# A change to a kernel

A Trainium2 kernel in raw Bass. Each change is traced through the code before it is run; then its result is given, and at the end why.

## The inputs

From the reference program:

~~~python
kernel_name = 'mk_early_fusion_d2_tok_img512_r4_6f2d3e'
~~~

The reference program's inputs, by name, type and shape:

~~~text
x: float32 [32, 1, 128, 128]
txt: float32 [32, 77, 128]
L0_tok_W1_w: float32 [128, 256]
L0_tok_W1_b: float32 [128]
L0_tok_W1_sw: float32 [128, 256]
L0_tok_W1_sb: float32 [128]
L0_tok_W2_w: float32 [128, 256]
L0_tok_W2_b: float32 [128]
L0_tok_W2_sw: float32 [128, 256]
L0_tok_W2_sb: float32 [128]
L0_tok_W3_w: float32 [128, 128]
L0_tok_W3_b: float32 [128]
L0_tok_eps_in1: float32 [256]
L0_tok_eps_out1: float32 [128]
L0_tok_eps_in2: float32 [256]
L0_tok_eps_out2: float32 [128]
L0_attn_w_qkv: float32 [384, 128]
L0_attn_w_proj: float32 [128, 128]
L0_attn_b_proj: float32 [128]
L0_ffn_gfc1_w: float32 [128, 128]
L0_ffn_gfc1_b: float32 [128]
L0_ffn_gfc2_w: float32 [8, 128]
L0_ffn_gfc2_b: float32 [8]
L0_ffn_W1: float32 [512, 128]
L0_ffn_b1: float32 [512]
L0_ffn_W2: float32 [128, 512]
L0_ffn_b2: float32 [128]
L0_ffn_ln_g: float32 [128]
L0_ffn_ln_b: float32 [128]
L0_ffn_tv_W1: float32 [8, 512, 128]
L0_ffn_tv_b1: float32 [8, 512]
L0_ffn_tv_W2: float32 [8, 128, 512]
L0_ffn_tv_b2: float32 [8, 128]
L0_ffn_tv_ln_g: float32 [8, 128]
L0_ffn_tv_ln_b: float32 [8, 128]
L1_attn_Wq: float32 [128, 128]
L1_attn_bq: float32 [128]
L1_attn_Wk: float32 [128, 128]
L1_attn_bk: float32 [128]
L1_attn_Wv: float32 [128, 128]
L1_attn_bv: float32 [128]
L1_attn_Wp: float32 [128, 128]
L1_attn_bp: float32 [128]
L1_ffn_gate_w: float32 [8, 128]
L1_ffn_biases: float32 [8]
L1_ffn_w1: float32 [8, 128, 256]
L1_ffn_w3: float32 [8, 128, 256]
L1_ffn_w2: float32 [8, 256, 128]
L1_ffn_sw1: float32 [128, 256]
L1_ffn_sw3: float32 [128, 256]
L1_ffn_sw2: float32 [256, 128]
~~~

## The kernel

This version passes the check below. Parts that the changes do not touch are left out, as marked.

~~~python
from contextlib import ExitStack
import concourse.bass as bass
from concourse import mybir
P = 128
B, NP_, NT, D = 32, 64, 77, 128
N = NP_ + NT
T = B * N
NTAIL = N - P
CH = 376
NCH = T // CH
SUB = 94
NSUB = CH // SUB
H, HD = 8, 16
KC = 40
HT = H * NTAIL
E = 8
F = 512
HID = 256
FW = F + 5
# ... lines 20 to 25 left out
AX = mybir.AxisListType.X
# ... lines 27 to 46 left out
def is_known(u):
    return isinstance(u, int)
def reuse(eng, sem, u, depth):
    if is_known(u):
        if u >= depth:
            eng.wait_ge(sem, u - depth + 1)
    else:
        eng.wait_ge(sem, u - depth + 1)
def reuse3(eng, sem, u):
    if not is_known(u) or u >= 2:
        eng.wait_ge(sem, u * 3 - 3)
def run_steps(eng, units, lag, body, head):
    total = units + lag
    rounds = (units - head) // 2
    for t in range(head):
        body(t, t % 2)
    with eng.Fori(0, rounds) as i:
        for r in range(2):
            body(i * 2 + (head + r), r)
    for t in range(head + 2 * rounds, total):
        body(t, t % 2)
def live(t, k, units):
    return not is_known(t) or 0 <= t - k < units
def early_fusion(nc, x, txt, tok, attn0, ffn, attn1, moe, const, out, stop=99):
    with ExitStack() as ctx:
        def sb(name, shape, dt=F32, scope=None):
            return (scope or ctx).enter_context(nc.sbuf_tensor(name, shape, dt))
        sems = {}
        def S(name):
            if name not in sems:
                sems[name] = ctx.enter_context(nc.semaphore(name))
            return sems[name]
        ps = [ctx.enter_context(nc.psum_tensor(f"ps{i}", [P, 512], F32)) for i in range(2)]
        ps3a = ctx.enter_context(nc.psum_tensor("ps3a", [P, 3, 512], F32))
        ps3b = ctx.enter_context(nc.psum_tensor("ps3b", [P, 3, 512], F32))
        bank = [ps[0][:, :], ps[1][:, :]] + [ps3a[:, i, :] for i in range(3)] + [ps3b[:, i, :] for i in range(3)]
        hT = sb("hT", [P, T])
        xn = sb("xn", [P, T])
# ... lines 85 to 87 left out
        pq = sb("pq", [P, 2, P])
        small = sb("small", [P, 64])
        early = ctx.enter_context(ExitStack())
        arena = sb("arena", [P, B * FW + B * F], scope=early)
        def C(name, rows=P):
            a, n = CONST[name]
            return cst[0:rows, a:a + n]
        def V(name, rows=P):
            return vec[0:rows, VEC[name]:VEC[name] + 1]
        def W(name):
            return wT[:, SLOT[name], :]
# ... lines 99 to 104 left out
        ident = C("ident")
# ... lines 106 to 117 left out
        tvln = sb("tvln", [P, 2, E], scope=early)
        used[0] = 0
        a_u = take(2 * N).rearrange("p (k n) -> p k n", k=2)
        a_x = take(2 * N).rearrange("p (k n) -> p k n", k=2)
        a_v = take(2 * 2 * P).rearrange("p (k m n) -> p k m n", k=2, m=2)
        a_e = take(2 * 2 * N).rearrange("p (k m n) -> p k m n", k=2, m=2)
        a_t = take(2 * 2 * N).rearrange("p (k m n) -> p k m n", k=2, m=2)
        a_m = take(2 * 6).rearrange("p (k m) -> p k m", k=2)
# ... lines 126 to 138 stand in the diff
        wparts = sb("wparts", [P, 2, 3 * (E + 1) * HID], F32R)
        ln_late = sb("ln_late", [P, 4, CH])
        middle = ctx.enter_context(ExitStack())
        wraw_e = sb("wraw_e", [P, 3 * (E + 1) * HID], scope=middle)
# ... lines 143 to 146 left out
        arena = sb("arena1", [P, 13000], scope=middle)
        used[0] = 0
        b_x = take(2 * N).rearrange("p (k n) -> p k n", k=2)
        b_xt = take(2 * HT).rearrange("p (k n) -> p k n", k=2)
        b_ek = take(2 * HT).rearrange("p (k n) -> p k n", k=2)
        b_q = take(2 * N).rearrange("p (k n) -> p k n", k=2)
        b_k = take(2 * N).rearrange("p (k n) -> p k n", k=2)
        b_km = take(2 * H * N).rearrange("p (k h n) -> p k h n", k=2, h=H)
        b_qm = take(2 * HT).rearrange("p (k h n) -> p k h n", k=2, h=H)
        b_v = take(2 * H * P).rearrange("p (k h n) -> p k h n", k=2, h=H)
        b_vt = take(2 * P).rearrange("p (k n) -> p k n", k=2)
        b_nm = take(2 * 9).rearrange("p (k h) -> p k h", k=2)
        b_s = take(2 * 9).rearrange("p (k h) -> p k h", k=2)
        b_r = take(2 * 9).rearrange("p (k h) -> p k h", k=2)
        b_e = take(2 * 9 * N).rearrange("p (k h n) -> p k h n", k=2, h=9)
        b_tt = take(2 * HT).rearrange("p (k n) -> p k n", k=2)
        b_et = take(2 * H * N).rearrange("p (k h n) -> p k h n", k=2, h=H)
        b_ett = take(2 * N).rearrange("p (k n) -> p k n", k=2)
        b_o = take(2 * N).rearrange("p (k n) -> p k n", k=2)
# ... lines 166 to 190 left out
        def chunk(buf, c, n=CH):
            return buf[:, bass.ds(c * n, n)]
        def sample(buf, b):
            return buf[:, bass.ds(b * N, N)]
        def meet(eng, phase):
            eng.drain().then_inc(S("phases_met"), 1)
            eng.wait_ge(S("phases_met"), 5 * (PHASES.index(phase) + 1))
        def merged_dst(w, c, s):
            if w == 0:
# ... lines 200 to 205 stand in the diff
                for half in range(2):
                    turns.append(("x", [(xq[:, t, 4 * half + i, k * P:(k + 1) * P], P) for i in range(4)],
# ... lines 208 to 219 left out
        def _(sp):
# ... lines 221 to 224 left out
            for k, n in enumerate(("1", "2")):
                sp.dma_start(wraw[:, k, :], tok[f"W{n}_w"]).then_inc(S("noise_in"), 16)
# ... lines 227 to 327 left out
        def ln_dve(dve, name):
            done = NCH * NORMS.index(name)
            ln_a = ln_early if name in ("ln1", "ln2") else ln_late
            def body(t, r):
                dve.wait_ge(S("ln_rs"), t + (done + 1))
                dve.tensor_tensor(chunk(xn, t), bank[r][:, 0:CH], ln_a[:, r, :], ALU.mult).then_inc(S("ln_out"), 1)
                if name == "lnf":
                    dve.wait_ge(S("ln_out"), t + (done + 1))
                    dve.tensor_scalar(chunk(xn, t), chunk(xn, t), V("lng"), V("lnb"), ALU.mult, ALU.add).then_inc(S("lnf_aff"), 1)
                    dve.wait_ge(S("lnf_aff"), t + 1)
                    dve.tensor_tensor(chunk(hT, t), chunk(hT, t), chunk(xn, t), ALU.add)
                if name == "lnm":
                    dve.wait_ge(S("ln_out"), t + (done + 1))
                    dve.tensor_copy(chunk(xh, t), chunk(xn, t)).then_inc(S("xh_ready"), 1)
            for t in range(NCH):
                body(t, t % 4)
        @block.gpsimd
# ... lines 345 to 352 stand in the diff
            if stop > 2:
                run_steps(pool, B, 0, stage0, 2)
            for ph in ("ln2", "ffn"):
                meet(pool, ph)
            if stop > 4:
                pool.wait_ge(S("mg_act"), 32)
# ... lines 359 to 365 stand in the diff
            step = (E + 1) * HID
            for k in range(3):
                pool.wait_ge(S("w_high"), k + 1)
                pool.tensor_tensor(wparts[:, 1, k * step:(k + 1) * step], wraw_e[:, k * step:(k + 1) * step],
                                   wparts[:, 0, k * step:(k + 1) * step].bitcast(F32), ALU.subtract)
            if stop > 6:
# ... lines 372 to 387 stand in the diff
                pool.tensor_tensor(chunk(xl, c), chunk(xn, c), chunk(xh, c).bitcast(F32), ALU.subtract)
            meet(pool, "gate")
# ... lines 390 to 402 left out
        def _(pe):
            pe.wait_ge(S("const_in"), 16)
            pe.wait_ge(S("psum_zero"), 8)
            for u, (kind, srcs, _, rows) in enumerate(turns):
# ... lines 407 to 416 left out
                for i, (src, rows) in enumerate(srcs):
                    mm = pe.transpose(bank[u % 4][:, i * rows:(i + 1) * rows], src, ident[0:rows, 0:rows])
# ... lines 419 to 424 left out
            pe.matmul(bank[4][:, 2 * P:2 * P + 1], W("Wp"), V("bv"), start=True, stop=True).then_inc(S("wprod"), 1)
            for c in range(4):
# ... lines 427 to 429 left out
                for k in range(2):
                    pe.matmul(bank[0], W("n1a" if k == 0 else "n1b"), xT[:, k, cols], start=k == 0, stop=k == 1)
                for k in range(2):
                    mm = pe.matmul(bank[1], W("n2a" if k == 0 else "n2b"), xT[:, k, cols], start=k == 0, stop=k == 1)
                mm.then_inc(S("tok_g"), 1)
# ... lines 435 to 437 left out
                pe.matmul(bank[2 + c % 2], W("W3"), tokx[:, c % 2, :], start=True, stop=True).then_inc(S("tok_y"), 1)
            meet(pe, "ln1")
            if stop > 1:
# ... lines 441 to 481 stand in the diff
            meet(pe, "ffn")
            if stop > 4:
                def gate_step(t, r):
                    reuse(pe, S("gh_done"), t, 2)
                    pe.matmul(bank[r][:, 0:GB], W("gfc1"), chunk(xn, t, GB), start=True, stop=True).then_inc(S("gh_mm"), 1)
                run_steps(pe, B // 2, 0, gate_step, 2)
                pe.wait_ge(S("gh_sum"), B // 2)
                pe.matmul(bank[2][0:E, 0:B], W("gfc2")[:, 0:E], ghm[:, :], start=True, stop=True).then_inc(S("g_mm"), 1)
                pe.wait_ge(S("g9_ready"), 2)
                pe.matmul(bank[3][0:72, 0:B], C("rep", E + 1), g9[:, 0:B], start=True, stop=True).then_inc(S("grep_mm"), 1)
                pe.wait_ge(S("tvb_in"), 64)
                for k in range(5):
                    mm = pe.matmul(bank[4][:, k * B:(k + 1) * B], tvb[:, k * P:(k + 1) * P], g9[:, 0:B], start=True, stop=True, skip_group_check=True)
                mm.then_inc(S("bm_mm"), 1)
                pe.wait_ge(S("gblk_ready"), 1)
                def merge(n, r):
                    pe.wait_ge(S(f"tv_in{r}"), n * 32 + 32)
                    for s in range(4):
                        if not (is_known(n) and n == 0):
                            pe.wait_ge(S("mg_act" if s % 2 == 0 else "mg_dve"), n * 4 + (2 * r + s // 2 - 3))
                        for k in range(2):
                            mm = pe.matmul(bank[4 * r + s][:, k * 256:(k + 1) * 256], tvc[:, r, (2 * s + k) * P:(2 * s + k + 1) * P],
# ... lines 504 to 513 left out
                def ffn_step(t, r):
                    if live(t, 0, B):
                        pe.wait_ge(S("f_w1"), t + 1)
                        reuse(pe, S("f_h_act"), t, 2)
                        reuse(pe, S("f_h_dve"), t, 2)
                        for k in range(4):
                            mm = pe.matmul(bank[2 * r + k // 2][:, (k % 2) * N:(k % 2) * N + N], wst[:, r, k * P:(k + 1) * P],
                                           sample(xn, t), start=True, stop=True, skip_group_check=True)
                        mm.then_inc(S("f_mm"), 1)
                    if live(t, 1, B):
                        q = (r - 1) % 2
                        pe.wait_ge(S("f_w2"), t)
                        pe.wait_ge(S("f_h_act"), t)
# ... lines 527 to 533 stand in the diff
            meet(pe, "lnf")
            if stop > 5:
                ln_pe(pe, "lnf")
            meet(pe, "lna")
            if stop > 6:
# ... lines 539 to 562 stand in the diff
                        if not (is_known(t) and t == 1):
                            pe.wait_ge(S("b_e_ready"), (t - 2) * 3 + (g + 1))
                        n = 3 if g < 2 else 2
                        mm = pe.matmul(ps3a[:, g, 0:n * N], b_q[:, q, 0:P], b_km[:, q, 3 * g:3 * g + n, :].rearrange("p h n -> p (h n)"), start=True, stop=True)
# ... lines 567 to 591 stand in the diff
            meet(pe, "gate")
            if stop > 8:
                def route_step(t, r):
                    if live(t, 1, NCH):
                        pe.wait_ge(S("r_sc"), t)
                        reuse(pe, S("r_s"), t - 1, 2)
                    if live(t, 0, NCH):
                        reuse(pe, S("r_sc"), t, 2)
                        pe.matmul(bank[r][0:E, 0:CH], W("gate")[:, 0:E], chunk(xn, t), start=True, stop=True).then_inc(S("r_mm"), 1)
                    if live(t, 1, NCH):
                        q = (r - 1) % 2
                        for s in range(NSUB):
                            mm = pe.transpose(bank[2 + q][0:SUB, s * E:(s + 1) * E], m_sc[0:E, q, s * SUB:(s + 1) * SUB], ident[0:E, 0:E])
                        mm.then_inc(S("r_tr"), 1)
                run_steps(pe, NCH, 1, route_step, 4)
                pe.wait_ge(S("comb"), 1)
                for c in range(NCH):
                    if c >= 4:
                        pe.wait_ge(S("ct"), c - 3)
                    for s in range(NSUB):
                        mm = pe.transpose(bank[4 + c % 4][0:KC, s * SUB:(s + 1) * SUB], m_c40[0:SUB, c * NSUB + s, :], ident[0:SUB, 0:SUB])
                    mm.then_inc(S("ct_tr"), 1)
            meet(pe, "moe")
            if stop > 8:
                pe.sem_inc(S("m_tr"), 1)
                pe.sem_inc(S("m_y"), 3)
                def turn_out(cb):
                    pe.wait_ge(S("cb_taken"), cb + 1)
                    for s in range(NSUB):
                        mm = pe.transpose(bank[7][0:SUB, s * P:(s + 1) * P], m_f[:, s * SUB:(s + 1) * SUB], ident)
# ... lines 622 to 661 left out
        def _(act):
# ... lines 663 to 675 left out
            for u, (kind, srcs, dst, rows) in enumerate(turns):
                if u % 2 == 0:
                    act.wait_ge(S("turned"), u + 1)
                    act.copy(dst, bank[u % 4][:, 0:len(srcs) * rows].rearrange("p (a b) -> p a b", a=len(srcs))).then_inc(S("turned_act"), 1)
            act.wait_ge(S("wprod"), 1)
            act.copy(pq[:, :, :], bank[4][:, 0:2 * P].rearrange("p (a b) -> p a b", a=2)).then_inc(S("pq_ready"), 1)
            act.activation(V("bpn"), bank[4][:, 2 * P:2 * P + 1], ACT.Identity, bias=V("bp")).then_inc(S("pq_ready"), 1)
# ... lines 683 to 687 left out
            if stop > 1:
                ln_act(act, "ln1")
            meet(act, "attn0")
            def attn0_step(t, r):
                if live(t, 0, B):
                    act.wait_ge(S("a_u_done"), t + 1)
                    reuse(act, S("a_s_done"), t, 2)
                    act.copy(a_u[:, r, :], bank[0][:, 0:N]).then_inc(S("a_u_ready"), 1)
                if live(t, 1, B):
                    q = (r - 1) % 2
                    act.wait_ge(S("a_m_ready"), t)
                    reuse(act, S("a_t_done"), t - 1, 2)
# ... lines 700 to 711 stand in the diff
            meet(act, "ffn")
            if stop > 4:
                def gate_step(t, r):
                    act.wait_ge(S("gh_mm"), t + 1)
                    reuse(act, S("gh_sum"), t, 2)
                    act.activation(hbuf[:, r, 0:2, :].rearrange("p a n -> p (a n)"), bank[r][:, 0:GB], ACT.Relu, bias=V("gfc1_b")).then_inc(S("gh_done"), 1)
                run_steps(act, B // 2, 0, gate_step, 2)
                for w in range(2):
                    with act.Fori(4 * w, 4 * w + 4) as n:
                        for r in range(2):
                            for s in (0, 2):
                                act.wait_ge(S("mg_mm"), n * 8 + (4 * r + s + 1))
                                act.copy(merged_dst(w, n * 2 + (r - 8 * w), s),
                                         bank[4 * r + s].rearrange("p (g j b) -> p g j b", g=2, j=8)).then_inc(S("mg_act"), 1)
                act.wait_ge(S("bm_copied"), 1)
                act.wait_ge(S("mg_act"), 32)
                act.wait_ge(S("mg_dve"), 32)
# ... lines 729 to 742 stand in the diff
                ln_act(act, "lnf")
            meet(act, "lna")
            if stop > 6:
# ... lines 746 to 761 stand in the diff
                    for h in range(9):
                        if h % 3 == 0:
                            act.wait_ge(S("b_nm_ready"), (t - 1) * 3 + (h // 3 + 1))
                        rows = P if h < 8 else HT
                        ins = act.activation(b_e[0:rows, q, h, :], ps3a[0:rows, h // 3, (h % 3) * N:(h % 3) * N + N], ACT.Exp,
                                             bias=b_nm[0:rows, q, h:h + 1], accum_out=b_s[0:rows, q, h:h + 1])
# ... lines 768 to 774 stand in the diff
            meet(act, "gate")
            if stop > 8:
                def route_step(t, r):
                    act.wait_ge(S("r_mm"), t + 1)
                    reuse(act, S("r_tr"), t, 2)
                    act.copy(m_sc[0:E, r, :], bank[r][0:E, 0:CH]).then_inc(S("r_sc"), 1)
                run_steps(act, NCH, 0, route_step, 2)
# ... lines 782 to 784 left out
                for c in range(NCH):
                    act.wait_ge(S("ct_tr"), c + 1)
                    act.copy(m_ct[0:KC, c * CH:(c + 1) * CH], bank[4 + c % 4][0:KC, 0:CH]).then_inc(S("ct"), 1)
            meet(act, "moe")
            if stop > 8:
                act.sem_inc(S("cb_taken"), 1)
                def out_act(n):
                    act.wait_ge(S("m_tr"), n + 1)
                    act.wait_ge(S("stored"), n * 16)
                    act.copy(m_o[0:SUB], bank[7][0:SUB].rearrange("p (s d) -> p s d", s=NSUB)).then_inc(S("out_copied"), 1)
# ... lines 795 to 821 left out
        def _(dve):
# ... lines 823 to 845 left out
            dve.tensor_scalar(W("Wp"), W("Wp"), D ** -0.5, None, ALU.mult).then_inc(S("wp_scaled"), 1)
# ... lines 847 to 854 left out
            for c in range(4):
# ... lines 856 to 874 left out
                dve.scalar_tensor_tensor(hT[:, 8 * c * N:(8 * c + 8) * N].rearrange("p (b n) -> p b n", n=N)[:, :, 0:NP_],
                                         bank[2 + c % 2].rearrange("p (b n) -> p b n", n=NP_), V("W3_b"),
                                         C("pos").unsqueeze(1).to_broadcast([P, 8, NP_]), ALU.add, ALU.add).then_inc(S("tok_h"), 1)
# ... lines 878 to 881 left out
            def attn0_step(t, r):
                if live(t, 2, B):
                    dve.wait_ge(S("a_e_ready"), t - 1)
                    dve.reciprocal(a_m[:, r, 4:5], a_m[:, r, 2:3]).then_inc(S("a_r"), 1)
                    dve.reciprocal(a_m[0:NTAIL, r, 5:6], a_m[0:NTAIL, r, 3:4]).then_inc(S("a_rt"), 1)
                    dve.wait_ge(S("a_r"), t - 1)
                    dve.tensor_scalar(a_e[:, r, 0, :], a_e[:, r, 0, :], a_m[:, r, 4:5], None, ALU.mult)
                    dve.wait_ge(S("a_rt"), t - 1)
                    dve.tensor_scalar(a_e[0:NTAIL, r, 1, :], a_e[0:NTAIL, r, 1, :], a_m[0:NTAIL, r, 5:6], None, ALU.mult).then_inc(S("a_a_ready"), 1)
                if live(t, 1, B):
                    q = (r - 1) % 2
                    dve.wait_ge(S("a_s_done"), t)
                    reuse(dve, S("a_e_ready"), t - 1, 2)
# ... lines 895 to 910 stand in the diff
            meet(dve, "ffn")
            if stop > 4:
                def gate_step(t, r):
                    dve.wait_ge(S("gh_done"), t + 1)
                    dve.tensor_reduce(ghm[:, bass.ds(t * 2, 2)], hbuf[:, r, 0:2, :], AX, ALU.add).then_inc(S("gh_sum"), 1)
                run_steps(dve, B // 2, 0, gate_step, 2)
# ... lines 917 to 919 left out
                dve.wait_ge(S("g9_ready"), 1)
                dve.tensor_scalar(g9[0:E, 0:B], bank[2][0:E, 0:B], 1.0 / N, g9[0:E, B:B + 1], ALU.mult, ALU.add).then_inc(S("g9_ready"), 1)
# ... lines 922 to 928 stand in the diff
                for w in range(2):
                    with dve.Fori(4 * w, 4 * w + 4) as n:
# ... lines 931 to 937 left out
                def ffn_step(t, r):
                    if live(t, 0, B):
# ... lines 940 to 951 stand in the diff
                ln_dve(dve, "lnf")
            meet(dve, "lna")
# ... lines 954 to 956 left out
                dve.tensor_copy(wparts[:, 0, k * step:(k + 1) * step], wraw_e[:, k * step:(k + 1) * step]).then_inc(S("w_high"), 1)
            if stop > 6:
# ... lines 959 to 1010 stand in the diff
            meet(dve, "gate")
            if stop > 8:
                dve.wait_ge(S("bias_in"), 16)
                def route_step(t, r):
                    dve.wait_ge(S("r_tr"), t + 1)
                    dve.tensor_copy(m_s[0:SUB, bass.ds(t * NSUB, NSUB), :], bank[2 + r][0:SUB, 0:NSUB * E].rearrange("p (s e) -> p s e", e=E)).then_inc(S("r_s"), 1)
                run_steps(dve, NCH, 0, route_step, 2)
                dve.wait_ge(S("r_s"), NCH)
                dve.tensor_copy(selr[0:KC, :], C("select", KC))
                count = [0]
                def chain(ins):
                    count[0] += 1
                    ins.then_inc(S("router"), 1)
# ... lines 1024 to 1093 left out
def diagonal(values, r):
    v = values[:, r].rearrange("p h n -> p (h n)")
    return bass.AP(v.tensor, v.offset, [v.ap[0], [P + HD, H], [1, HD]])
# ... lines 1097 to 1143 left out
~~~

## The check

Each version is built for the chip and then run in the instruction-level simulator with its race detector on. The run must end, and the outputs must be finite and agree with the reference within bounds. A version can fail by a data race, a semaphore race, a deadlock, NaN or inf, wrong values, a read of memory that it has not written, or a refusal by the build. The simulator fills memory that was never written with NaN and refuses most reads of bytes that still belong to an earlier tile.

## Change 1, to the kernel above

~~~diff
--- before.py
+++ after.py
@@ -126,13 +126,13 @@
         used[0] = 0
         w1m = take(B * FW).rearrange("p (b f) -> p b f", b=B)
         w2m = take(B * F).rearrange("p (b f) -> p b f", b=B)
-        tvc = sb("tvc", [72, 2, 1024], scope=early)
+        tvc = sb("tvc", [P, 2, 1024], scope=early)
         tvb = sb("tvb", [E + 1, F + D], scope=early)
         g9 = sb("g9", [E + 1, B + 1], scope=early)
-        gblk = sb("gblk", [72, 8, B], scope=early)
+        gblk = sb("gblk", [P, 8, B], scope=early)
         gcol = sb("gcol", [72, B], scope=early)
         ghm = sb("ghm", [P, B], scope=early)
-        wst = sb("wst", [P, 2, FW + F], scope=early)
+        wst = sb("wst", [P, 2, 2 * F], scope=early)
         hbuf = sb("hbuf", [P, 2, 4, N], scope=early)
         ln_early = wst[:, :, :].rearrange("p k n -> p (k n)")[:, 0:4 * CH].rearrange("p (k n) -> p k n", k=4)
         early.close()
@@ -200,6 +200,8 @@
                 return w1m[:, :, 0:F].rearrange("p b (j g) -> p g j b", j=8)[:, bass.ds(c * 8 + 2 * s, 2)]
             v = w2m[:, :, :].rearrange("p b (k j g) -> p g k j b", k=4, j=8)
             return v[:, bass.ds(c * 2 + s // 2, 1), 2 * (s % 2):2 * (s % 2) + 2].rearrange("p a k j b -> p (a k) j b")
+        def merged_bias(b, k):
+            return w1m[:, bass.ds(b, 1), F + k]
         turns = []
         for t in range(2):
             for k in range(2):
@@ -345,8 +347,10 @@
         def _(pool):
             pool.memset(V("eps"), LN_EPS).then_inc(S("eps_set"), 1)
             pool.memset(g9[:, B:B + 1], 1.0).then_inc(S("g9_ones"), 1)
-            for ph in ("ln1", "attn0"):
-                meet(pool, ph)
+            meet(pool, "ln1")
+            pool.memset(tvc[64:P, :, :], 0.0).then_inc(S("tvc_zero"), 1)
+            pool.memset(gblk[64:P, :, :], 0.0).then_inc(S("tvc_zero"), 1)
+            meet(pool, "attn0")
             def stage0(t, r):
                 reuse(pool, S("a_v_done"), t, 2)
                 pool.tensor_copy(a_x[:, r, :], sample(xn, t)).then_inc(S("a_x_ready"), 1)
@@ -359,7 +363,7 @@
                 pool.wait_ge(S("mg_dve"), 32)
                 def stage_w(t, r):
                     reuse(pool, S("f_y"), t, 2)
-                    pool.tensor_copy(wst[:, r, FW:FW + F], w2m[:, bass.ds(t, 1), :].rearrange("p a f -> p (a f)")).then_inc(S("f_w2"), 1)
+                    pool.tensor_copy(wst[:, r, F:2 * F], w2m[:, bass.ds(t, 1), :].rearrange("p a f -> p (a f)")).then_inc(S("f_w2"), 1)
                 run_steps(pool, B, 0, stage_w, 2)
             meet(pool, "lnf")
             meet(pool, "lna")
@@ -372,16 +376,19 @@
                 pool.memset(b_v[:, :, :, :], 0.0).then_inc(S("b_v_zero"), 1)
             meet(pool, "attn1")
             def masked_keys(t, r):
-                reuse(pool, S("b_v_done"), t, 2)
-                pool.tensor_copy(b_x[:, r, :], sample(xn, t))
-                pool.tensor_copy(b_xt[:, r, :].rearrange("p (h n) -> p h n", h=H),
-                                 xn[:, bass.ds(t * N + P, NTAIL)].unsqueeze(1).to_broadcast([P, H, NTAIL])).then_inc(S("b_x_ready"), 1)
-                pool.wait_ge(S("b_k_ready"), t + 1)
-                reuse3(pool, S("b_s_done"), t)
-                pool.tensor_tensor(b_km[:, r], b_k[:, r, :].unsqueeze(1).to_broadcast([P, H, N]),
-                                   C("hmask").unsqueeze(2).to_broadcast([P, H, N]), ALU.mult).then_inc(S("b_km_ready"), 1)
+                if live(t, 0, B):
+                    pool.wait_ge(S("b_k_ready"), t + 1)
+                    reuse3(pool, S("b_s_done"), t)
+                    pool.tensor_tensor(b_km[:, r], b_k[:, r, :].unsqueeze(1).to_broadcast([P, H, N]),
+                                       C("hmask").unsqueeze(2).to_broadcast([P, H, N]), ALU.mult).then_inc(S("b_km_ready"), 1)
+                if live(t, 1, B):
+                    q = (r - 1) % 2
+                    reuse(pool, S("b_v_done"), t - 1, 2)
+                    pool.tensor_copy(b_x[:, q, :], sample(xn, t - 1))
+                    pool.tensor_copy(b_xt[:, q, :].rearrange("p (h n) -> p h n", h=H),
+                                     xn[:, bass.ds((t - 1) * N + P, NTAIL)].unsqueeze(1).to_broadcast([P, H, NTAIL])).then_inc(S("b_x_ready"), 1)
             if stop > 6:
-                run_steps(pool, B, 0, masked_keys, 2)
+                run_steps(pool, B, 1, masked_keys, 4)
             meet(pool, "lnm")
             for c in range(NCH if stop > 7 else 0):
                 pool.wait_ge(S("xh_ready"), c + 1)
@@ -441,41 +448,39 @@
                 ln_pe(pe, "ln1")
             meet(pe, "attn0")
             def attn0_step(t, r):
+                q = (r - 1) % 2
                 if live(t, 0, B):
                     reuse(pe, S("a_u_ready"), t, 1)
                     pe.matmul(bank[0][:, 0:N], pq[:, 0, :], sample(xn, t), start=True, stop=True).then_inc(S("a_u_done"), 1)
-                if live(t, 2, B):
-                    q = r
-                    pe.wait_ge(S("a_a_ready"), t - 1)
-                    reuse(pe, S("a_t_ready"), t - 2, 2)
+                if live(t, 3, B):
+                    pe.wait_ge(S("a_a_ready"), t - 2)
+                    reuse(pe, S("a_t_ready"), t - 3, 2)
                     tp = bank[5 + q]
                     pe.transpose(tp[:, 0:P], a_e[:, q, 0, 0:P], ident)
                     pe.transpose(tp[:, P:N], a_e[0:NTAIL, q, 1, 0:P], ident[0:NTAIL, 0:NTAIL])
                     pe.transpose(tp[0:NTAIL, N:N + P], a_e[:, q, 0, P:N], ident)
                     pe.transpose(tp[0:NTAIL, N + P:2 * N], a_e[0:NTAIL, q, 1, P:N], ident[0:NTAIL, 0:NTAIL]).then_inc(S("a_t_done"), 1)
                 if live(t, 1, B):
-                    q = (r - 1) % 2
                     pe.wait_ge(S("a_u_ready"), t)
                     reuse(pe, S("a_e_ready"), t - 1, 2)
                     sc = bank[1 + q]
                     pe.matmul(sc[:, 0:N], a_u[:, q, 0:P], sample(xn, t - 1), start=True, stop=True)
                     pe.matmul(sc[0:NTAIL, N:2 * N], a_u[:, q, P:N], sample(xn, t - 1), start=True, stop=True, skip_group_check=True).then_inc(S("a_s_done"), 1)
-                if live(t, 2, B):
-                    pe.wait_ge(S("a_x_ready"), t - 1)
-                    reuse(pe, S("a_v_ready"), t - 2, 1)
-                    pe.matmul(bank[7][:, 0:P], a_x[:, r, 0:P], pq[:, 1, :], start=True, stop=True)
-                    pe.matmul(bank[7][0:NTAIL, P:2 * P], a_x[:, r, P:N], pq[:, 1, :], start=True, stop=True, skip_group_check=True).then_inc(S("a_v_done"), 1)
                 if live(t, 3, B):
-                    q = (r - 3) % 2
-                    pe.wait_ge(S("a_v_ready"), t - 2)
-                    pe.wait_ge(S("a_t_ready"), t - 2)
-                    reuse(pe, S("a_h"), t - 3, 2)
-                    o = bank[3 + q][:, 0:N]
-                    pe.matmul(o, W("v0"), sample(xn, t - 3), start=True, stop=False)
-                    pe.matmul(o, a_v[:, q, 0, :], a_t[:, q, 0, :], start=False, stop=False)
-                    pe.matmul(o, a_v[0:NTAIL, q, 1, :], a_t[0:NTAIL, q, 1, :], start=False, stop=True).then_inc(S("a_o_done"), 1)
+                    pe.wait_ge(S("a_x_ready"), t - 2)
+                    reuse(pe, S("a_v_ready"), t - 3, 1)
+                    pe.matmul(bank[7][:, 0:P], a_x[:, q, 0:P], pq[:, 1, :], start=True, stop=True)
+                    pe.matmul(bank[7][0:NTAIL, P:2 * P], a_x[:, q, P:N], pq[:, 1, :], start=True, stop=True, skip_group_check=True).then_inc(S("a_v_done"), 1)
+                if live(t, 4, B):
+                    pe.wait_ge(S("a_v_ready"), t - 3)
+                    pe.wait_ge(S("a_t_ready"), t - 3)
+                    reuse(pe, S("a_h"), t - 4, 2)
+                    o = bank[3 + r][:, 0:N]
+                    pe.matmul(o, W("v0"), sample(xn, t - 4), start=True, stop=False)
+                    pe.matmul(o, a_v[:, r, 0, :], a_t[:, r, 0, :], start=False, stop=False)
+                    pe.matmul(o, a_v[0:NTAIL, r, 1, :], a_t[0:NTAIL, r, 1, :], start=False, stop=True).then_inc(S("a_o_done"), 1)
             if stop > 2:
-                run_steps(pe, B, 3, attn0_step, 6)
+                run_steps(pe, B, 4, attn0_step, 6)
             meet(pe, "ln2")
             if stop > 3:
                 ln_pe(pe, "ln2")
@@ -527,7 +532,7 @@
                         pe.wait_ge(S("f_h_dve"), t)
                         reuse(pe, S("f_res"), t - 1, 2)
                         for k in range(4):
-                            mm = pe.matmul(bank[4 + q][:, 0:N], wst[:, q, FW + k * P:FW + (k + 1) * P], hbuf[:, q, k, :],
+                            mm = pe.matmul(bank[4 + q][:, 0:N], wst[:, q, F + k * P:F + (k + 1) * P], hbuf[:, q, k, :],
                                            start=k == 0, stop=k == 3)
                         mm.then_inc(S("f_y"), 1)
                 run_steps(pe, B, 1, ffn_step, 4)
@@ -539,24 +544,35 @@
                 ln_pe(pe, "lna")
             meet(pe, "attn1")
             def attn1_step(t, r):
+                q = (r - 1) % 2
                 if live(t, 0, B):
-                    reuse(pe, S("b_vm_ready"), t, 1)
+                    reuse(pe, S("b_vm_ready"), t - 2, 1)
+                    if is_known(t) and 0 < t < 3:
+                        pe.wait_ge(S("b_k_ready"), t)
                     xs = sample(xn, t)
                     pe.matmul(bank[0][:, 0:N], W("Wq"), xs, start=True, stop=True)
                     pe.matmul(bank[0][:, N:2 * N], W("Wk"), xs, start=True, stop=True, skip_group_check=True).then_inc(S("b_qk_done"), 1)
-                if live(t, 2, B):
-                    pe.wait_ge(S("b_en_ready"), t - 1)
-                    pe.wait_ge(S("b_tt_ready"), t - 1)
-                    reuse(pe, S("b_et_act"), t - 2, 1)
-                    reuse(pe, S("b_et_dve"), t - 2, 1)
-                    ee = b_e[:, r]
+                if live(t, 4, B):
+                    pe.wait_ge(S("b_o_ready"), t - 3)
+                    pe.matmul(bank[1][:, 256:256 + N], W("Wp"), b_o[:, r, :], start=True, stop=True).then_inc(S("b_y_done"), 1)
+                if live(t, 3, B):
+                    pe.wait_ge(S("b_en_ready"), t - 2)
+                    pe.wait_ge(S("b_tt_ready"), t - 2)
+                    reuse(pe, S("b_et_act"), t - 3, 1)
+                    reuse(pe, S("b_et_dve"), t - 3, 1)
+                    ee = b_e[:, q]
                     for h in range(H):
                         pe.transpose(bank[5 + h // 4][:, (h % 4) * P:(h % 4) * P + P], ee[:, h, 0:P], ident)
                     pe.transpose(bank[7][:, 0:HT], ee[0:HT, 8, 0:P], ident[0:HT, 0:HT])
-                    pe.transpose(bank[7][0:HT, HT:HT + P], b_ek[:, r, :], ident)
-                    pe.matmul(bank[7][0:HT, HT + P:HT + N], b_tt[0:HT, r, :], C("dsel", HT), start=True, stop=True, skip_group_check=True).then_inc(S("b_t_done"), 1)
+                    pe.transpose(bank[7][0:HT, HT:HT + P], b_ek[:, q, :], ident)
+                    pe.matmul(bank[7][0:HT, HT + P:HT + N], b_tt[0:HT, q, :], C("dsel", HT), start=True, stop=True, skip_group_check=True).then_inc(S("b_t_done"), 1)
+                if live(t, 2, B):
+                    pe.wait_ge(S("b_x_ready"), t - 1)
+                    pe.wait_ge(S("b_k_ready"), min(t + 1, B) if is_known(t) else t + 1)
+                    pe.matmul(bank[0][:, 0:P], b_x[:, r, 0:P], W("Wv"), start=True, stop=True)
+                    pe.matmul(bank[0][0:HT, P:2 * P], b_xt[:, r, :], W("Wv"),
+                              start=True, stop=True, skip_group_check=True).then_inc(S("b_v_done"), 1)
                 if live(t, 1, B):
-                    q = (r - 1) % 2
                     pe.wait_ge(S("b_km_ready"), t)
                     pe.wait_ge(S("b_qm_ready"), t)
                     for g in range(3):
@@ -567,25 +583,17 @@
                         if g == 2:
                             mm = pe.matmul(ps3a[0:HT, 2, 2 * N:3 * N], b_qm[:, q].rearrange("p h n -> p (h n)"), b_k[:, q, :], start=True, stop=True, skip_group_check=True)
                         mm.then_inc(S("b_s_done"), 1)
-                if live(t, 2, B):
-                    pe.wait_ge(S("b_et_act"), t - 1)
-                    pe.wait_ge(S("b_et_dve"), t - 1)
-                    reuse(pe, S("b_h"), t - 2, 1)
+                if live(t, 3, B):
+                    pe.wait_ge(S("b_et_act"), t - 2)
+                    pe.wait_ge(S("b_et_dve"), t - 2)
+                    pe.wait_ge(S("b_vm_ready"), t - 2)
+                    reuse(pe, S("b_h"), t - 3, 1)
                     o = bank[1][:, 0:N]
                     for h in range(H):
-                        pe.matmul(o, b_v[:, r, h, :], b_et[:, r, h, :], start=h == 0, stop=False)
-                    pe.matmul(o, b_vt[0:HT, r, :], b_ett[0:HT, r, :], start=False, stop=True).then_inc(S("b_o_done"), 1)
-                if live(t, 0, B):
-                    pe.wait_ge(S("b_x_ready"), t + 1)
-                    pe.wait_ge(S("b_k_ready"), t + 1)
-                    pe.matmul(bank[0][:, 0:P], b_x[:, r, 0:P], W("Wv"), start=True, stop=True)
-                    pe.matmul(bank[0][0:HT, P:2 * P], b_xt[:, r, :], W("Wv"),
-                              start=True, stop=True, skip_group_check=True).then_inc(S("b_v_done"), 1)
-                if live(t, 2, B):
-                    pe.wait_ge(S("b_o_ready"), t - 1)
-                    pe.matmul(bank[1][:, 256:256 + N], W("Wp"), b_o[:, r, :], start=True, stop=True).then_inc(S("b_y_done"), 1)
+                        pe.matmul(o, b_v[:, q, h, :], b_et[:, q, h, :], start=h == 0, stop=False)
+                    pe.matmul(o, b_vt[0:HT, q, :], b_ett[0:HT, q, :], start=False, stop=True).then_inc(S("b_o_done"), 1)
             if stop > 6:
-                run_steps(pe, B, 2, attn1_step, 4)
+                run_steps(pe, B, 4, attn1_step, 6)
             meet(pe, "lnm")
             if stop > 7:
                 ln_pe(pe, "lnm")
@@ -700,12 +708,12 @@
                     act.activation(a_e[:, q, 0, :], bank[1 + q][:, 0:N], ACT.Exp, bias=a_m[:, q, 0:1], scale=D ** -0.5, accum_out=a_m[:, q, 2:3])
                     act.activation(a_e[0:NTAIL, q, 1, :], bank[1 + q][0:NTAIL, N:2 * N], ACT.Exp, bias=a_m[0:NTAIL, q, 1:2], scale=D ** -0.5,
                                    accum_out=a_m[0:NTAIL, q, 3:4]).then_inc(S("a_e_ready"), 1)
-                if live(t, 2, B):
-                    act.wait_ge(S("a_v_done"), t - 1)
-                    reuse(act, S("a_o_done"), t - 2, 2)
-                    act.copy(a_v[:, r].rearrange("p m n -> p (m n)"), bank[7][:, 0:2 * P]).then_inc(S("a_v_ready"), 1)
+                if live(t, 3, B):
+                    act.wait_ge(S("a_v_done"), t - 2)
+                    reuse(act, S("a_o_done"), t - 3, 2)
+                    act.copy(a_v[:, (r - 3) % 2].rearrange("p m n -> p (m n)"), bank[7][:, 0:2 * P]).then_inc(S("a_v_ready"), 1)
             if stop > 2:
-                run_steps(act, B, 2, attn0_step, 4)
+                run_steps(act, B, 3, attn0_step, 4)
             meet(act, "ln2")
             if stop > 3:
                 ln_act(act, "ln2")
@@ -729,14 +737,13 @@
                 def ffn_step(t, r):
                     if live(t, 0, B):
                         reuse(act, S("f_mm"), t, 2)
-                        reuse(act, S("f_res"), t, 2)
-                        act.copy(wst[:, r, 0:FW], w1m[:, bass.ds(t, 1), :].rearrange("p a f -> p (a f)")).then_inc(S("f_w1"), 1)
+                        act.copy(wst[:, r, 0:F], w1m[:, bass.ds(t, 1), 0:F].rearrange("p a f -> p (a f)")).then_inc(S("f_w1"), 1)
                     if live(t, 1, B):
                         q = (r - 1) % 2
                         act.wait_ge(S("f_mm"), t)
                         reuse(act, S("f_y"), t - 1, 2)
-                        act.activation(hbuf[:, q, 0, :], bank[2 * q][:, 0:N], ACT.Relu, bias=wst[:, q, F:F + 1])
-                        act.activation(hbuf[:, q, 1, :], bank[2 * q][:, N:2 * N], ACT.Relu, bias=wst[:, q, F + 1:F + 2]).then_inc(S("f_h_act"), 1)
+                        act.activation(hbuf[:, q, 0, :], bank[2 * q][:, 0:N], ACT.Relu, bias=merged_bias(t - 1, 0))
+                        act.activation(hbuf[:, q, 1, :], bank[2 * q][:, N:2 * N], ACT.Relu, bias=merged_bias(t - 1, 1)).then_inc(S("f_h_act"), 1)
                 run_steps(act, B, 1, ffn_step, 4)
             meet(act, "lnf")
             if stop > 5:
@@ -746,16 +753,16 @@
                 ln_act(act, "lna")
             meet(act, "attn1")
             def attn1_step(t, r):
-                if live(t, 2, B):
-                    act.wait_ge(S("b_t_done"), t - 1)
-                    reuse(act, S("b_o_done"), t - 2, 2)
-                    act.copy(b_et[:, r, 0:4, 0:P], bank[5].rearrange("p (h n) -> p h n", h=4)).then_inc(S("b_et_act"), 1)
                 if live(t, 0, B):
                     act.wait_ge(S("b_qk_done"), t + 1)
                     reuse3(act, S("b_s_done"), t)
                     act.activation(b_q[:, r, :], bank[0][:, 0:N], ACT.Identity, bias=V("bq")).then_inc(S("b_q_ready"), 1)
                     reuse(act, S("b_km_ready"), t, 2)
                     act.activation(b_k[:, r, :], bank[0][:, N:2 * N], ACT.Identity, bias=V("bk")).then_inc(S("b_k_ready"), 1)
+                if live(t, 3, B):
+                    act.wait_ge(S("b_t_done"), t - 2)
+                    reuse(act, S("b_o_done"), t - 3, 2)
+                    act.copy(b_et[:, (r - 3) % 2, 0:4, 0:P], bank[5].rearrange("p (h n) -> p h n", h=4)).then_inc(S("b_et_act"), 1)
                 if live(t, 1, B):
                     q = (r - 1) % 2
                     reuse(act, S("b_t_done"), t - 1, 2)
@@ -768,7 +775,7 @@
                         if h % 3 == 2:
                             ins.then_inc(S("b_e_ready"), 1)
             if stop > 6:
-                run_steps(act, B, 2, attn1_step, 4)
+                run_steps(act, B, 3, attn1_step, 4)
             meet(act, "lnm")
             if stop > 7:
                 ln_act(act, "lnm")
@@ -895,16 +902,16 @@
                     dve.tensor_reduce(a_m[:, q, 0:2], bank[1 + q][:, 0:2 * N].rearrange("p (a n) -> p a n", a=2), AX, ALU.max, negate=True).then_inc(S("a_mx"), 1)
                     dve.wait_ge(S("a_mx"), t)
                     dve.tensor_scalar(a_m[:, q, 0:2], a_m[:, q, 0:2], D ** -0.5, None, ALU.mult).then_inc(S("a_m_ready"), 1)
-                if live(t, 2, B):
-                    dve.wait_ge(S("a_t_done"), t - 1)
-                    reuse(dve, S("a_o_done"), t - 2, 2)
-                    dve.tensor_copy(a_t[:, r].rearrange("p m n -> p (m n)"), bank[5 + r][:, 0:2 * N]).then_inc(S("a_t_ready"), 1)
                 if live(t, 3, B):
                     q = (r - 3) % 2
-                    dve.wait_ge(S("a_o_done"), t - 2)
-                    dve.scalar_tensor_tensor(sample(hT, t - 3), bank[3 + q][:, 0:N], V("b_proj"), sample(hT, t - 3), ALU.add, ALU.add).then_inc(S("a_h"), 1)
+                    dve.wait_ge(S("a_t_done"), t - 2)
+                    reuse(dve, S("a_o_done"), t - 3, 2)
+                    dve.tensor_copy(a_t[:, q].rearrange("p m n -> p (m n)"), bank[5 + q][:, 0:2 * N]).then_inc(S("a_t_ready"), 1)
+                if live(t, 4, B):
+                    dve.wait_ge(S("a_o_done"), t - 3)
+                    dve.scalar_tensor_tensor(sample(hT, t - 4), bank[3 + r][:, 0:N], V("b_proj"), sample(hT, t - 4), ALU.add, ALU.add).then_inc(S("a_h"), 1)
             if stop > 2:
-                run_steps(dve, B, 3, attn0_step, 6)
+                run_steps(dve, B, 4, attn0_step, 6)
             meet(dve, "ln2")
             if stop > 3:
                 ln_dve(dve, "ln2")
@@ -922,7 +929,7 @@
                 dve.wait_ge(S("grep_mm"), 1)
                 dve.tensor_copy(gcol[:, :], bank[3][0:72, 0:B]).then_inc(S("gcol_ready"), 1)
                 dve.wait_ge(S("gcol_ready"), 1)
-                dve.tensor_tensor(gblk[:, :, :], gcol[:, :].unsqueeze(1).to_broadcast([72, 8, B]),
+                dve.tensor_tensor(gblk[0:72, :, :], gcol[:, :].unsqueeze(1).to_broadcast([72, 8, B]),
                                   C("jmask", 72).unsqueeze(2).to_broadcast([72, 8, B]), ALU.mult).then_inc(S("gblk_ready"), 1)
                 dve.wait_ge(S("bm_mm"), 1)
                 dve.tensor_copy(w1m[:, :, F:F + 5].rearrange("p b k -> p k b"), bank[4][:, 0:5 * B].rearrange("p (k b) -> p k b", k=5)).then_inc(S("bm_copied"), 1)
@@ -940,12 +947,12 @@
                         dve.wait_ge(S("f_mm"), t + 1)
                         reuse(dve, S("f_y"), t, 2)
                         for k in (2, 3):
-                            ins = dve.tensor_scalar(hbuf[:, r, k, :], bank[2 * r + 1][:, (k - 2) * N:(k - 1) * N], wst[:, r, F + k:F + k + 1], 0.0, ALU.add, ALU.max)
+                            ins = dve.tensor_scalar(hbuf[:, r, k, :], bank[2 * r + 1][:, (k - 2) * N:(k - 1) * N], merged_bias(t, k), 0.0, ALU.add, ALU.max)
                         ins.then_inc(S("f_h_dve"), 1)
                     if live(t, 1, B):
                         q = (r - 1) % 2
                         dve.wait_ge(S("f_y"), t)
-                        dve.scalar_tensor_tensor(sample(xn, t - 1), bank[4 + q][:, 0:N], wst[:, q, F + 4:F + 5], sample(xn, t - 1), ALU.add, ALU.add).then_inc(S("f_res"), 1)
+                        dve.scalar_tensor_tensor(sample(xn, t - 1), bank[4 + q][:, 0:N], merged_bias(t - 1, 4), sample(xn, t - 1), ALU.add, ALU.add).then_inc(S("f_res"), 1)
                 run_steps(dve, B, 1, ffn_step, 4)
             meet(dve, "lnf")
             if stop > 5:
@@ -959,52 +966,49 @@
                 ln_dve(dve, "lna")
             meet(dve, "attn1")
             def attn1_step(t, r):
+                q = (r - 1) % 2
                 if live(t, 2, B):
-                    dve.wait_ge(S("b_t_done"), t - 1)
+                    dve.wait_ge(S("b_e_ready"), t * 3 - 3)
+                    dve.reciprocal(b_r[:, r, 0:8], b_s[:, r, 0:8]).then_inc(S("b_r1"), 1)
+                    dve.reciprocal(b_r[0:HT, r, 8:9], b_s[0:HT, r, 8:9]).then_inc(S("b_r2"), 1)
+                    dve.wait_ge(S("b_r1"), t - 1)
+                    dve.tensor_tensor(b_ek[:, r, :].rearrange("p (h n) -> p h n", h=H), b_e[:, r, 0:8, P:N], b_r[:, r, 0:8].unsqueeze(2).to_broadcast([P, H, NTAIL]), ALU.mult)
+                    dve.tensor_tensor(b_e[:, r, 0:8, 0:P], b_e[:, r, 0:8, 0:P], b_r[:, r, 0:8].unsqueeze(2).to_broadcast([P, H, P]), ALU.mult)
+                    dve.wait_ge(S("b_r2"), t - 1)
+                    dve.tensor_scalar(b_e[0:HT, r, 8, :], b_e[0:HT, r, 8, :], b_r[0:HT, r, 8:9], None, ALU.mult).then_inc(S("b_en_ready"), 1)
+                    dve.wait_ge(S("b_en_ready"), t - 1)
+                    dve.tensor_tensor(b_tt[0:HT, r, :].rearrange("p (h n) -> p h n", h=H), b_e[0:HT, r, 8, P:N].unsqueeze(1).to_broadcast([HT, H, NTAIL]),
+                                      C("tmask", HT).rearrange("p (h n) -> p h n", h=H), ALU.mult).then_inc(S("b_tt_ready"), 1)
+                if live(t, 4, B):
+                    dve.wait_ge(S("b_y_done"), t - 3)
+                    dve.scalar_tensor_tensor(sample(hT, t - 4), bank[1][:, 256:256 + N], V("bpn"), sample(hT, t - 4), ALU.add, ALU.add).then_inc(S("b_h"), 1)
+                if live(t, 3, B):
+                    dve.wait_ge(S("b_t_done"), t - 2)
+                    reuse(dve, S("b_o_done"), t - 3, 2)
+                    dve.tensor_copy(b_et[:, q, 4:8, 0:P], bank[6].rearrange("p (h n) -> p h n", h=4))
+                    dve.tensor_copy(b_et[:, q, :, P:N], bank[7][:, 0:HT].rearrange("p (h n) -> p h n", h=H))
+                    dve.tensor_copy(b_ett[0:HT, q, :], bank[7][0:HT, HT:HT + N]).then_inc(S("b_et_dve"), 1)
+                if live(t, 2, B):
+                    dve.wait_ge(S("b_v_done"), t - 1)
                     reuse(dve, S("b_o_done"), t - 2, 2)
-                    dve.tensor_copy(b_et[:, r, 4:8, 0:P], bank[6].rearrange("p (h n) -> p h n", h=4))
-                    dve.tensor_copy(b_et[:, r, :, P:N], bank[7][:, 0:HT].rearrange("p (h n) -> p h n", h=H))
-                    dve.tensor_copy(b_ett[0:HT, r, :], bank[7][0:HT, HT:HT + N]).then_inc(S("b_et_dve"), 1)
+                    dve.tensor_copy(diagonal(b_v, r), bank[0][:, 0:P].rearrange("p (h d) -> p h d", h=H))
+                    dve.tensor_tensor(b_vt[0:HT, r, :], bank[0][0:HT, P:2 * P], C("vmask", HT), ALU.mult).then_inc(S("b_vm_ready"), 1)
+                if live(t, 1, B):
+                    for g in range(3):
+                        dve.wait_ge(S("b_s_done"), (t - 1) * 3 + (g + 1))
+                        dve.tensor_reduce(b_nm[:, q, 3 * g:3 * g + 3], ps3a[:, g, 0:3 * N].rearrange("p (h n) -> p h n", h=3), AX, ALU.max, negate=True).then_inc(S("b_nm_ready"), 1)
                 if live(t, 0, B):
                     dve.wait_ge(S("b_q_ready"), t + 1)
                     reuse3(dve, S("b_s_done"), t)
                     dve.tensor_tensor(b_qm[:, r], b_q[:, r, P:N].unsqueeze(1).to_broadcast([P, H, NTAIL]),
                                       C("hmask").unsqueeze(2).to_broadcast([P, H, NTAIL]), ALU.mult).then_inc(S("b_qm_ready"), 1)
-                if live(t, 1, B):
-                    q = (r - 1) % 2
-                    for g in range(3):
-                        dve.wait_ge(S("b_s_done"), (t - 1) * 3 + (g + 1))
-                        if g == 0:
-                            reuse(dve, S("b_en_ready"), t - 1, 2)
-                        dve.tensor_reduce(b_nm[:, q, 3 * g:3 * g + 3], ps3a[:, g, 0:3 * N].rearrange("p (h n) -> p h n", h=3), AX, ALU.max, negate=True).then_inc(S("b_nm_ready"), 1)
-                if live(t, 2, B):
-                    dve.wait_ge(S("b_o_done"), t - 1)
-                    reuse(dve, S("b_y_done"), t - 2, 2)
-                    dve.tensor_copy(b_o[:, r, :], bank[1][:, 0:N]).then_inc(S("b_o_ready"), 1)
-                if live(t, 0, B):
-                    dve.wait_ge(S("b_v_done"), t + 1)
-                    reuse(dve, S("b_o_done"), t, 2)
-                    dve.tensor_copy(diagonal(b_v, r), bank[0][:, 0:P].rearrange("p (h d) -> p h d", h=H))
-                    dve.tensor_tensor(b_vt[0:HT, r, :], bank[0][0:HT, P:2 * P], C("vmask", HT), ALU.mult).then_inc(S("b_vm_ready"), 1)
-                if live(t, 2, B):
-                    dve.wait_ge(S("b_y_done"), t - 1)
-                    dve.scalar_tensor_tensor(sample(hT, t - 2), bank[1][:, 256:256 + N], V("bpn"), sample(hT, t - 2), ALU.add, ALU.add).then_inc(S("b_h"), 1)
-                if live(t, 1, B):
-                    q = (r - 1) % 2
-                    dve.wait_ge(S("b_e_ready"), (t - 1) * 3 + 3)
-                    dve.reciprocal(b_r[:, q, 0:8], b_s[:, q, 0:8]).then_inc(S("b_r1"), 1)
-                    dve.reciprocal(b_r[0:HT, q, 8:9], b_s[0:HT, q, 8:9]).then_inc(S("b_r2"), 1)
-                    dve.wait_ge(S("b_r1"), t)
-                    dve.tensor_tensor(b_ek[:, q, :].rearrange("p (h n) -> p h n", h=H), b_e[:, q, 0:8, P:N], b_r[:, q, 0:8].unsqueeze(2).to_broadcast([P, H, NTAIL]), ALU.mult)
-                    dve.tensor_tensor(b_e[:, q, 0:8, 0:P], b_e[:, q, 0:8, 0:P], b_r[:, q, 0:8].unsqueeze(2).to_broadcast([P, H, P]), ALU.mult)
-                    dve.wait_ge(S("b_r2"), t)
-                    dve.tensor_scalar(b_e[0:HT, q, 8, :], b_e[0:HT, q, 8, :], b_r[0:HT, q, 8:9], None, ALU.mult).then_inc(S("b_en_ready"), 1)
-                    dve.wait_ge(S("b_en_ready"), t)
-                    dve.tensor_tensor(b_tt[0:HT, q, :].rearrange("p (h n) -> p h n", h=H), b_e[0:HT, q, 8, P:N].unsqueeze(1).to_broadcast([HT, H, NTAIL]),
-                                      C("tmask", HT).rearrange("p (h n) -> p h n", h=H), ALU.mult).then_inc(S("b_tt_ready"), 1)
+                if live(t, 3, B):
+                    dve.wait_ge(S("b_o_done"), t - 2)
+                    reuse(dve, S("b_y_done"), t - 3, 2)
+                    dve.tensor_copy(b_o[:, q, :], bank[1][:, 0:N]).then_inc(S("b_o_ready"), 1)
             if stop > 6:
                 dve.wait_ge(S("b_v_zero"), 1)
-                run_steps(dve, B, 2, attn1_step, 4)
+                run_steps(dve, B, 4, attn1_step, 6)
             meet(dve, "lnm")
             if stop > 7:
                 ln_dve(dve, "lnm")
~~~

### Trace

1. Hunks in order.
   - `tvc` and `gblk` go from 72 to P partitions. `wst` goes to `2 * F` columns.
   - `merged_bias` is new and reads `w1m` directly.
   - Pool zeroes `tvc[64:P]` and `gblk[64:P]` between two meets, and `stage_w` writes column F onward.
   - Pool `masked_keys` is split, with `b_x` delayed by one step.
   - PE attn0 moves to lags 3 and 4 (banks 0 to 7), and the PE ffn offset changes.
   - PE attn1 moves to lags 0 to 4 (banks 0, 1, 5, 6, 7, `ps3a`).
   - ACT attn0, ffn and attn1 change, with the `f_res` wait dropped.
   - DVE attn0, `gblk[0:72]`, ffn biases and attn1 change, with a `b_en_ready` wait dropped.

2. Space: `tvc` and `gblk` keep their bytes per partition, and `wst` shrinks from 2058 to 2048 floats. `ln_early` needs 4*376 = 1504, so it fits.

3. Zeroing. Are all 128 rows defined at the merge matmul, whose left operand is `tvc[:, r, ...]`? Rows 64 to 127 are zeroed. DVE later writes `gblk[0:72]`, so rows 72 to 127 stay 0. Both memsets precede `meet(pool, "attn0")`, whose drain and wait order them before DVE and PE in "ffn"; nobody needs to wait on `tvc_zero`. Loads of `tvc` rows stand in left-out SP lines. If one is issued before the "attn0" meet, it would race on rows 64 to 71; if one writes `tvc[:, r, :]` from 72 rows, it no longer fits. Those lines are not visible. The threshold of 32 per turn shows two loads, which fits separate 64-row and 8-row pieces. The right operand of that matmul is left out too.

4. Operand forms. Does `w1m[:, bass.ds(t, 1), 0:F].rearrange("p a f -> p (a f)")` merge, with row step 517 and width 512? The a dimension has size 1. `merged_dst` already merges `(a k)` with a step that does not match k, so size-1 merging works. `w1m[:, bass.ds(b, 1), F + k]` is [P, 1], fp32 in SBUF, legal as a pointer scalar or bias. Its offset is a register value inside `Fori`; the Trainium skill does not forbid that.

5. Who orders the bias columns? DVE writes them and increments `bm_copied`. ACT waits `bm_copied` >= 1. DVE waits `f_mm` >= t+1, which follows PE's `f_w1` wait, which follows ACT's wait, so the write is complete. The dropped `f_res` wait guarded only bias columns in `wst`. Slot r columns 0:F are guarded by `reuse(act, S("f_mm"), t, 2)`, and bank 4+q by PE's own `f_res` wait. The W2 part now sits at F:2F on both Pool and PE.

6. attn0 trips. PE and DVE use head 6 and lag 4: 13 rounds cover t = 6..31, tail 32..35. ACT uses head 4 and lag 3: t = 4..31, tail 32..34. At t=10, r=0, q=1:
   - PE transposes sample 7 from `a_e[:, 1]` after `a_a_ready` >= 8, into bank 6, after `a_t_ready` >= 6 (sample 5 copied).
   - v(7) goes into bank 7 after `a_v_ready` >= 7.
   - o(6) uses slot 0 and bank 3, after `a_v_ready` and `a_t_ready` >= 7 and `a_h` >= 5 (sample 4).
   ACT's exp of sample 9 overwrites slot 1 after `a_t_done` >= 8, so sample 7 is transposed. All slots agree.

7. Can attn0 stall? PE step 10 needs sample 7 normalised, done in DVE step 9, which needs exp(7) from ACT step 8. ACT step 10 then needs the transposes of 7 and `a_m_ready` >= 10. The latter comes from DVE step 10 after scores(9) from PE step 10. There is no loop. At t=35 only o(31) and its residual remain, with counts of 32.

8. attn1 bank 0, the tightest reuse. At t=0, qk(0). At t=1 and t=2 PE waits `b_k_ready` >= t, so ACT has read the previous qk. v(0) at t=2 waits `b_k_ready` >= 3, so qk(2) is read. At t=3, `reuse(..., t - 2, 1)` waits `b_vm_ready` >= 1. In the loop, t=10: qk(10) waits vm count 8 (v(7) read); v(8) waits `b_k_ready` >= 11. In order.

9. The tail drops live(t, 0) and its `b_vm_ready` wait. At t=32, v(30) overwrites v(29); who says v(29) was read? The live-3 wait at t=31 asks only 29. But at t=32 PE first runs live 4: `b_o_ready` >= 29, sample 28, copied last in DVE step 31, after vm(29) in that same step. The Trainium skill gives VectorE a strict FIFO and has the next op start only after the pipe empties, so vm(29) has finished. At t=33 `b_o_ready` >= 30 comes from DVE step 32, after vm(30). Then `min(t + 1, B)` holds the `b_k_ready` target at 32, so no hang there either.

10. Bank 1. y(t-4) is written at step t after `b_o_ready` >= t-3. Was y(t-5) read? Step t-1 waited `b_h` >= t-4 before its o matmul. At t=5 that was `b_h` >= 1. o(t-3) waits `b_h` >= t-3, so neither DVE read of bank 1 is open when it starts. t=35 writes y(31) after step 34 asked `b_h` >= 31.

11. Other slots in attn1.
   - `b_nm`: the dropped wait is covered by DVE's opening `b_e_ready` >= 3t-3; at t=3 that is 6, so exp(0) has read slot 0.
   - `b_ek` and `b_tt`, sample t-2: DVE step t-1 already waited `b_t_done` >= t-3, so sample t-4 is transposed.
   - `b_v`: `b_o_done` >= t-3, sample t-4. `b_et`: >= t-4, sample t-5. `b_o`: `b_y_done` >= t-4.
   - `b_x`: Pool waits `b_v_done` >= t-2 before sample t-1; PE waits `b_x_ready` >= t-1 for sample t-2.
   - `b_s` and `b_e`: ACT's `b_t_done` wait follows both the reciprocal and `b_tt`.
   - `b_r1`, `b_r2` and `b_en_ready` stand at t-1 after sample t-2, matching the waits.
   - The scores matmuls keep their `b_km_ready` and `b_qm_ready` counts.

12. attn1 cycle check at step 10. PE: y(6) needs DVE step 9; transposes(7) need DVE step 9; v(8) needs ACT step 10's first block, which needs qk(10) and `b_s_done` >= 27 from PE step 9. s(9) needs qm(9), DVE step 9. o(7) needs `b_et_act` (ACT step 10 after transposes), `b_et_dve`, `b_vm_ready` >= 8 and `b_h` >= 7. DVE step 10 issues b_h(6) before et(7), which is after y(6) on PE. DVE's closing `b_o_done` >= 8 comes after all of these. No cycle. At t=3, `b_h` with u=0 needs no wait, and at t=4 it needs y(0), issued earlier in the same step.

13. Weighing. No printed line yields a fault. The riskiest new access is v(30) into bank 0 at t=32, closed by `pe.wait_ge(S("b_o_ready"), t - 3)`. The remaining doubts are the unseen SP loads of `tvc` against the new memset, and register-held bias offsets. The forecast is that the version passes.

Verdict before the run: it passes the check (chance of passing: 82 in 100).

### Result

The version passed the check.

## Why change 1 passed

A near version failed with a data race:

~~~text
PsumBankConflict: PSUM bank conflict (core 0): Activation READ(ps0) and the earlier PE WRITE(ps0) both use PSUM bank 0, partitions 0-31, and nothing orders them: the earlier instruction is PE instruction #994 and engine Activation is only synchronized with PE instructions through #992.
Prior Instruction I-1329 :  PE Matmult out=[dt.float32@ps0_set+141:[[512, 128], [1, 141]]] in=[dt.float32@xn_set+141:[[4512, 128], [1, 141]], dt.float32@wT_set+640:[[2048, 128], [1, 128]]] start_tensor_calc=True stop_tensor_calc=True tile_size=(128, 128) tile_position=(0, 0)  update:S[b_qk_done]++1
[cut]
~~~

From that version to this one:

~~~diff
--- before.py
+++ after.py
@@ -548,4 +548,6 @@
                 if live(t, 0, B):
                     reuse(pe, S("b_vm_ready"), t - 2, 1)
+                    if is_known(t) and 0 < t < 3:
+                        pe.wait_ge(S("b_k_ready"), t)
                     xs = sample(xn, t)
                     pe.matmul(bank[0][:, 0:N], W("Wq"), xs, start=True, stop=True)
~~~

The change moves v(t-2) to two steps after qk(t-2), both in bank 0. In steady state one wait covers the bank. At t=10, `reuse(pe, S("b_vm_ready"), t - 2, 1)` waits for 8, so v(7) has been read by DVE. v(7) itself waited for `b_k_ready` >= 10, so ACT had read qk(9).

The opening steps have no such chain. With known t, `reuse` gives no wait for t - 2 below 1, so t=1 and t=2 pass freely and no v has yet been issued. The added lines `if is_known(t) and 0 < t < 3:` and `pe.wait_ge(S("b_k_ready"), t)` close exactly those two steps. At t=3 the wait for `b_vm_ready` >= 1 takes over, because v(0) needed `b_k_ready` >= 3.

The near version lacks only these lines. Its message names PE #994, a matmul writing `ps0_set+141` from `xn_set+141`: the key half of qk(1). ACT is synchronised only through #992, likely the end of qk(0), so the read is likely ACT's copy of qk(0) out of bank 0. The message states the rule: same bank and partitions, nothing orders the two. The PSUM page calls this a hardware error on trn2. The passing simulator run settles nothing about the chip.

The trace in hindsight. The forecast was right. Step 8 decided it: it found the extra `b_k_ready` waits at t=1 and t=2 and handed over to `b_vm_ready` >= 1 at t=3. Its counts recompute. The last step ranked v(30) as riskiest, while the near version's fault lay in step 8's place.

Step 9 says the skill "has the next op start only after the pipe empties". The VectorE page adds that a next op that is not held starts earlier. Its order of vm(29) before b_o(28) therefore rests on the in-order DVE queue, with b_nm and b_qm work between; the simulator accepted it.

Step 3 guessed at the left-out `tvc` loads, and step 4 rested partly on the skill's silence about register offsets. The pass settles both for the checker.

To carry over. When a software pipeline's lag grows and two products share a PSUM bank, trace the first steps by hand: where a `reuse` wait gives nothing, check that another wait or a `meet` covers the earlier reader, and add a separate wait if none does.
